# A change to a kernel

A Trainium2 kernel in raw Bass. Each change is traced through the code before it is run; then its result is given, and at the end why.

## The inputs

From the reference program:

~~~python
kernel_name = 'mk_gnn_resnorm_d2_gnn_r8_6b7390'
~~~

The reference program's inputs, by name, type and shape:

~~~text
x: float32 [1250, 512]
src: int32 [21250]
dst: int32 [21250]
edge_weight: float32 [21250]
node_vec1: float32 [1250, 1]
L0_gnn_f_w1: float32 [64, 16]
L0_gnn_f_b1: float32 [16]
L0_gnn_f_w2: float32 [16, 16]
L0_gnn_f_b2: float32 [16]
L0_gnn_s1_w: float32 [4, 16, 512]
L0_gnn_s1_b: float32 [4, 512]
L0_gnn_b1_w: float32 [4, 16, 512]
L0_gnn_b1_b: float32 [4, 512]
L0_gnn_wq: float32 [4, 512, 512]
L0_gnn_bq: float32 [4, 512]
L0_gnn_wk: float32 [4, 512, 512]
L0_gnn_bk: float32 [4, 512]
L0_gnn_wv: float32 [4, 512, 512]
L0_gnn_bv: float32 [4, 512]
L0_gnn_wo: float32 [4, 512, 512]
L0_gnn_bo: float32 [4, 512]
L0_gnn_s2_w: float32 [4, 16, 512]
L0_gnn_s2_b: float32 [4, 512]
L0_gnn_b2_w: float32 [4, 16, 512]
L0_gnn_b2_b: float32 [4, 512]
L0_gnn_m_w1: float32 [4, 512, 512]
L0_gnn_m_b1: float32 [4, 512]
L0_gnn_m_w2: float32 [4, 512, 512]
L0_gnn_m_b2: float32 [4, 512]
L1_gnn_weight: float32 [512, 512]
~~~

## The kernel

This version passes the check below. Parts that the changes do not touch are left out, as marked.

~~~python
from contextlib import ExitStack
import concourse.bass as bass
from concourse import mybir
ALU = mybir.AluOpType
ACT = mybir.ActivationFunctionType
AX = mybir.AxisListType
F32 = mybir.dt.float32
F32R = mybir.dt.float32r
BF16 = mybir.dt.bfloat16
F16 = mybir.dt.float16
I32 = mybir.dt.int32
P = 128
N = 1250
NT = -(-N // P)
NP = NT * P
LAST = N - (NT - 1) * P
D = 512
KT = D // P
H = 4
DH = D // H
LAYERS = 4
C16 = 16
# ... lines 23 to 27 left out
GK = 3
GE = GK * P
NG = -(-E // GE)
WIN = 28
SLOT = 128
CHUNK_G = 4
# ... lines 34 to 36 left out
UNROLL_G = 2 * CHUNK_G
# ... lines 38 to 42 left out
SLOTS = 6
STACK = SLOTS * C16 + 4
MB2_AT = 5
AHEAD_PIECES = KT + 2
S1, S2, B1, B2, BV, BO, MB2 = range(7)
KINDS, CKINDS = 7, 4
BIAS_ROWS = 3 * LAYERS * KT
BIG = 3.0e38
COND_PART = (0, 0, 0, 1, 1, 2)
WEIGHT_PART = (0, 1, 2, 0, 1, 0)
# ... lines 53 to 65 stand in the diff
TURN = (6.28125, 2029.0 / 2 ** 20, TWO_PI - 6.28125 - 2029.0 / 2 ** 20)
MAGIC = 1.5 * 2 ** 23
PI_IN = 3.1415925
# ... lines 69 to 79 left out
QKO = KT
MLP1 = QKO + 3 * H
MLP2 = MLP1 + KT
# ... lines 83 to 88 left out
PER = dict(
# ... lines 90 to 99 left out
    piece_hi=4 * H + 2 * KT, piece_split=4 * H + 2 * KT, pads_zero=3,
    bias_cur=1,
)
def build(nc, T, out):
    ctx = ExitStack()
    with ctx:
        def sb(name, shape, dt, c=ctx):
            return c.enter_context(nc.sbuf_tensor(name, shape, dt))
        def sem(name):
            return ctx.enter_context(nc.semaphore(name))
        w_dram = nc.dram_tensor("w_table", [NT, P, N], F32).ap()
        l_dram = nc.dram_tensor("l_table", [NT, P, N], F32).ap()
        w_stack = nc.dram_tensor("w_stack", [SLOTS, C16, CKINDS, LAYERS, D], BF16).ap()
        b_stack = nc.dram_tensor("b_stack", [3, KINDS, LAYERS, D], BF16).ap()
        ident = sb("ident", [P, P], F32)
        cstack = sb("cstack", [STACK, NP], BF16)
        stacks = sb("stacks_sb", [STACK, KINDS - 1, D], BF16)
# ... lines 117 to 124 left out
        drop = sb("drop", [P, 1], F32)
        nmax = sb("nmax", [P, 4], F32)
# ... lines 127 to 152 stand in the diff
            x0 = sb("x0", [P, NT, D], F32, fin)
        with ExitStack() as tables:
            CW = sb("CW", [P, 2, NT, N], F32, tables)
# ... lines 156 to 176 left out
        with ExitStack() as prep:
            rest_of_weights = sb("rest_of_weights", [P, V_HEAD], F32, prep)
            with ExitStack() as load:
                iota_i = sb("iota_i", [P, NP], I32, load)
# ... lines 181 to 197 left out
        with ExitStack() as fin:
            z_hi = sb("z_hi", [P, NT, D], F32R, fin)
            z_lo = sb("z_lo", [P, NT, D], F32R, fin)
        v_hi = sb("v_hi", [P, NT, D], F32R)
# ... lines 202 to 207 stand in the diff
                wpart = sb("wpart", [P, 3, NG, GK], BF16, prep)
        with ExitStack() as prep:
            row_part += [sb(f"row_part{i}", [KINDS + CKINDS * C16, LAYERS * D], BF16, prep) for i in (1, 2)]
            bias_rows = sb("bias_rows", [BIAS_ROWS, P], F32, prep)
# ... lines 212 to 218 left out
        with ExitStack() as prep:
# ... lines 220 to 222 left out
            iota_h = sb("iota_h", [P, NP], F16, prep)
# ... lines 224 to 228 left out
        prob = sb("prob", [P, 3, NP], F32)
        ps = ctx.enter_context(nc.psum_tensor("ps", [P, 8 * 512], F32))
        def bank(b, lo=0, hi=512):
            return ps[:, b * 512 + lo:b * 512 + hi]
        S = {name: sem(name) for name in PER}
        piece_in = [sem(f"piece_in{i}") for i in range(2)]
# ... lines 235 to 246 stand in the diff
        a_dist, a_onehot = sem("a_dist"), sem("a_onehot")
        e_win, e_parts, e_onehot, e_sum, e_count, e_chain = (sem(n) for n in ("e_win", "e_parts", "e_onehot", "e_sum", "e_count", "e_chain"))
        g_chain, g_onehot, g_sum = (sem(n) for n in ("g_chain", "g_onehot", "g_sum"))
# ... lines 250 to 256 stand in the diff
        fvar, x0_bn = sem("fvar"), sem("x0_bn")
        pool_passed, dve_passed, act_passed = sem("pool_passed"), sem("dve_passed"), sem("act_passed")
        z_ready, z_hi_done, z_split, pad_zero = (sem(n) for n in ("z_ready", "z_hi_done", "z_split", "pad_zero"))
# ... lines 260 to 266 stand in the diff
            return 7 if name in LATE_VALUES else (4, 7)[JOBS.index(name) % 2]
        def qk_bank(h, c):
# ... lines 269 to 271 left out
        def nt(t):
            return slice(t * P, (t + 1) * P)
        def y_tile(t):
            return yT[:, t, 0], yT[:, t, 1]
        def y_cols(k, lo, hi):
            return yT[:, lo // P:hi // P, 0, k, :], yT[:, lo // P:hi // P, 1, k, :]
        NCHUNKS = ((0, 512), (512, 1024), (1024, NP))
        def round_view(PT, n, r):
            b = bank(5 + n % 2)
            if r == 2:
                return (PT[:, 8:10, :].rearrange("p d (j c) -> p j d c", j=2),
                        b.rearrange("p (j d c) -> p j d c", j=2, d=2))
            j, d = ROUNDS[r][0]
            return PT[:, d:d + 4, j * P:(j + 1) * P], b.rearrange("p (d c) -> p d c", d=4)
        def pieces(h, g, r):
# ... lines 287 to 290 left out
            if r == 3 and g == 0:
                return [QKO + 3 * h + 2]
# ... lines 293 to 298 stand in the diff
                return raw, wv_hi[:, n, :], wv_lo[:, n, :]
            if n >= MLP1:
                which, t = divmod(n - MLP1, KT)
                return raw, mw_hi[which][:, t, :], mw_lo[which][:, t, :]
            what = (n - QKO) % 3
            if what == 2:
                return raw, wo_hi[:], wo_lo[:]
            return raw.rearrange("p (t n) -> p t n", t=KT), wqk_hi[:, what], wqk_lo[:, what]
        def store(sp, j):
            n = P if j < NT - 1 else LAST
            sp.wait_ge(res_ready, j + 1)
            sp.dma_start(out[j * P:j * P + n, :], res[0:n, j % 2, :]).then_inc(stored[j % 2], 16)
# ... lines 311 to 318 stand in the diff
                sp.dma_start(dst[0:FULL_G, :], src[0:rows].rearrange("(g e) -> g e", e=GE)).then_inc(loaded, 16)
# ... lines 320 to 328 stand in the diff
            for k, name in enumerate(("s1_w", "s2_w", "b1_w", "b2_w")):
                rows = slice(KINDS + k * C16, KINDS + (k + 1) * C16)
                sp.dma_start(row_raw[rows, :].rearrange("j (l d) -> j l d", l=LAYERS),
                             T["L0_gnn_" + name].rearrange("l j d -> j l d")).then_inc(rows_in, 16)
# ... lines 333 to 340 stand in the diff
            sp.wait_ge(row_parts, 3)
            for i, part in enumerate(WEIGHT_PART):
                for k in range(CKINDS):
                    sp.dma_start(w_stack[i, :, k].rearrange("j l d -> j (l d)"),
                                 row_part[part][KINDS + k * C16:KINDS + (k + 1) * C16, :]).then_inc(stack_out, 16)
            for part in range(3):
                sp.dma_start(b_stack[part].rearrange("k l d -> k (l d)"), row_part[part][0:KINDS, :]).then_inc(stack_out, 16)
            def load_stacks(l, w, b, loaded):
                sp.dma_start(stacks[0:SLOTS * C16, w, :],
                             w_stack[:, :, w, bass.ds(l, 1), :].rearrange("i j k o d -> (i j) k (o d)")).then_inc(loaded, 16)
                sp.dma_start(stacks[SLOTS * C16:SLOTS * C16 + 3, b, :],
                             b_stack[:, b, bass.ds(l, 1), :].rearrange("i k o d -> i k (o d)")).then_inc(loaded, 16)
            def start_rows(l):
# ... lines 354 to 385 stand in the diff
            sp.wait_ge(tables_done, 1)
            for i in range(3):
# ... lines 388 to 400 stand in the diff
            def layer(l, ahead):
                sp.wait_ge(S["m2_ready"], START + l * NT)
                load_stacks(l, slice(S2, CKINDS, 2), slice(S2, CKINDS, 2), stacks2_in)
                sp.dma_start(stacks[SLOTS * C16:SLOTS * C16 + 3, MB2_AT:MB2_AT + 1, :],
                             b_stack[:, MB2:KINDS, bass.ds(l, 1), :].rearrange("i k o d -> i k (o d)")).then_inc(stacks2_in, 16)
# ... lines 406 to 438 left out
        def _(pool):
            pool.memset(src_i[:], -1).then_inc(pre_set, 1)
            pool.memset(nil[:], 0.0).then_inc(iota_set, 1)
            pool.memset(ident[:], 0.0).then_inc(iota_set, 1)
            pool.iota(iota_i[:], [[1, NP]], base=0, channel_multiplier=0).then_inc(iota_set, 1)
# ... lines 444 to 461 stand in the diff
            def link(m):
# ... lines 463 to 501 stand in the diff
                pool.tensor_copy(cparts[:, :, 3, :], c32[:, 1]).then_inc(cond_parts, 1)
                link(pool.tensor_copy(cparts[:, :, 4, :], c32[:, 1]))
                pool.wait_ge(cond_parts, 1)
                link(pool.tensor_tensor(c32[:, 1], c32[:, 1], cparts[:, :, 3, :], ALU.subtract))
                pool.tensor_copy(cparts[:, :, 5, :], c32[:, 1]).then_inc(cond_parts, 1)
# ... lines 507 to 516 stand in the diff
                with pool.If(flag < 1):
                    pool.wait_ge(e_win, c + 1)
# ... lines 519 to 528 left out
            def layer(l, ahead):
# ... lines 530 to 540 left out
                def rest(n, after=0):
                    wait("piece_hi", after * PER["piece_hi"] + n + 1)
                    raw, hi, lo = piece_parts(n)
                    pool.tensor_tensor(lo, raw, hi.bitcast(F32), ALU.subtract).then_inc(S["piece_split"], 1)
# ... lines 545 to 553 left out
                    wait("h_relu", 0)
                    settled()
# ... lines 556 to 561 stand in the diff
                settled()
                for b in range(3):
                    pool.memset(prob[:, b, N:NP], 0.0).then_inc(S["pads_zero"], 1)
# ... lines 565 to 598 left out
            for n in range(2 * NT):
                i = n % 4
                pool.wait_ge(fstats, n + 1)
                pool.tensor_scalar(rs[:, i:i + 1], mv[:, i, 1:2], EPS, None, ALU.add).then_inc(fvar, 1)
                pool.wait_ge(fvar, n + 1)
                pool.tensor_tensor(rs[:, i:i + 1], rs[:, i:i + 1], half[:], ALU.pow).then_inc(frstd, 1)
# ... lines 605 to 612 stand in the diff
            def biases():
                act.wait_ge(bias_turned, 1)
                act.activation(bias_all[:].rearrange("p k l t -> p (k l t)"), bank(7, 0, BIAS_ROWS), ACT.Copy)\
                   .then_inc(bias_copied, 1)
            def row_hi(i):
                if i == 0:
                    act.wait_ge(rows_in, 16 * (KINDS + CKINDS))
                else:
                    act.wait_ge(rchain, i)
# ... lines 622 to 629 stand in the diff
            def silu(i):
                lo, hi = NCHUNKS[i]
                act.wait_ge(hraw, i + 1)
                act.activation(hcond[:, lo:hi], ps[0:C16, (6 + i % 2) * 512:(6 + i % 2) * 512 + hi - lo], ACT.Silu, bias=f_b1[:, 0:1])\
                   .then_inc(hsilu, 1)
            def cond_copy():
                act.wait_ge(cond_raw, 1)
                raw = bank(7, 0, NT * C16).rearrange("p (t c) -> p t c", c=C16)
                act.activation(c32[:, 0], raw, ACT.Copy).then_inc(cond_hi, 1)
                act.activation(cparts[:, :, 0:3, :], raw.unsqueeze(2).to_broadcast([P, NT, 3, C16]), ACT.Copy).then_inc(cond_hi, 1)
            def cond_stack():
                act.wait_ge(cond_turned, 1)
# ... lines 642 to 651 stand in the diff
                for work in between.get(n, ()):
                    work()
                if n % UNROLL_G == DVE_GROUP:
# ... lines 655 to 670 left out
            def log_counts(n):
                t = L_ORDER[n]
                act.activation(CW[:, 0, t, :], CW[:, 0, t, :], ACT.Ln, bias=tiny[:]).then_inc(mask_ln, 1)
                act.wait_ge(mask_ln, 2 * n + 1)
                if n >= 2:
                    act.wait_ge(mask_done, n - 1)
                act.activation(lneg[:, n % 2, :], CW[:, 0, t, :], ACT.Relu, bias=drop[:], scale=ABSENT / 40).then_inc(mask_ln, 1)
            def layer(l, ahead):
                def wait(name, n):
                    act.wait_ge(S[name], START + l * PER[name] + n)
                def y_hi_(n, after=0):
                    t = n % NT
                    wait("y_turned", after * PER["y_turned"] + n + 1)
                    if l == 0 and n < NT and not after:
                        weights_stored(t)
                    act.activation(y_tile(t)[0], bank(5 + n % 2).rearrange("p (k c) -> p k c", k=KT),
                                   ACT.Copy).then_inc(S["y_hi"], 1)
# ... lines 688 to 694 stand in the diff
                        at += hi - lo
                    m.then_inc(S["qk_hi"], 1)
# ... lines 697 to 736 left out
                def piece_hi(n, after=0):
# ... lines 738 to 746 left out
                    raw, hi, _ = piece_parts(n)
# ... lines 748 to 753 left out
                wait("m2_ready", 0)
                wait("bias_cur", 1)
# ... lines 756 to 761 stand in the diff
                        for n in ACT_L_AT.get(t, ()):
                            log_counts(n)
# ... lines 764 to 831 left out
            for j in range(NT):
                for r, (lo, hi) in enumerate(WT_ROUNDS):
# ... lines 834 to 837 left out
                    act.activation(WT_hi[:, j % 2, lo:hi, :], bank(5 + n % 2, 0, (hi - lo) * P).rearrange("p (k c) -> p k c", c=P),
                                   ACT.Copy).then_inc(wt_hi_done, 1)
        @block.vector
# ... lines 841 to 857 stand in the diff
            dve.tensor_copy(ef[:, 2, :], dst_i[:]).then_inc(dst_cast, 1)
            dve.wait_ge(dst_cast, 1)
            link(dve.tensor_reduce(gcol[:, 0:1], ef[:, 2, :], AX.X, ALU.min))
            link(dve.tensor_scalar(gcol[:, 0:1], gcol[:, 0:1], float(N - WIN), None, ALU.min))
            dve.tensor_scalar(ef[:, 1, :], ef[:, 2, :], gcol[:, 0:1], None, ALU.subtract).then_inc(off_made, 1)
            dve.wait_ge(off_made, 1)
            dve.tensor_reduce(gcol[:, 1:2], ef[:, 1, :], AX.X, ALU.max).then_inc(off_made, 1)
            cols = GK * NG
# ... lines 866 to 880 left out
            link(dve.tensor_copy(parts[2], wres[:]))
            turned(2, 3).then_inc(eplan, 1)
            link(dve.tensor_reduce(viol[:], grow[:, 1, :], AX.X, ALU.max))
# ... lines 884 to 889 stand in the diff
                                  iota_h[:, 0:WIN].unsqueeze(1).unsqueeze(1).to_broadcast([P, CHUNK_G, GK, WIN]),
# ... lines 891 to 896 left out
            flag = dve.value_load(grow_i[0:1, NG:NG + 1], min_val=0, max_val=1)
            with dve.If(flag < 1):
                window(0, slice(0, CHUNK_G))
                for j in range(AHEAD):
                    for b in range(GK if j == DVE_GROUP else GK - 1):
# ... lines 902 to 908 stand in the diff
                dve.wait_ge(S["bn_done"], START + t + 1)
                dve.bn_aggr(mv[:, t, :], bn[:, t % 2, :]).then_inc(S["stats_ready"], 1)
            def groups(i):
                for j in range(UNROLL_G):
                    dve.wait_ge(e_sum, START + i * UNROLL_G + j + 1)
                    base = dve.value_load(grow_i[0:1, bass.ds(i * UNROLL_G + j, 1)], min_val=0, max_val=N - WIN)
                    sums = ps[:, (j % 2) * 3 * 512:(j % 2) * 3 * 512 + NT * SLOT].rearrange("p (t s) -> p t s", s=SLOT)
                    sums = sums[:, :, 0:4 * WIN].rearrange("p t (k w) -> p k t w", k=4)
                    counts = CW[:, 0, :, bass.ds(base, WIN)]
                    weights = CW[:, 1, :, bass.ds(base, WIN)]
                    at = START + i * 3 * UNROLL_G + 3 * j
                    ahead = bass.ds(i * UNROLL_G + j + AHEAD, 1)
                    dve.wait_ge(e_chain, at)
                    dve.tensor_tensor(weights, weights, sums[:, 1], ALU.add).then_inc(e_chain, 1)
                    dve.wait_ge(e_count, START + i * UNROLL_G + j)
                    dve.tensor_tensor(counts, counts, sums[:, 0], ALU.add).then_inc(e_count, 1)
                    dve.wait_ge(e_chain, at + 1)
                    dve.tensor_tensor(weights, weights, sums[:, 2], ALU.add).then_inc(e_chain, 1)
                    sources(j + AHEAD, 0, ahead)
                    dve.wait_ge(e_chain, at + 2)
                    dve.tensor_tensor(weights, weights, sums[:, 3], ALU.add).then_inc(e_chain, 1)
                    sources(j + AHEAD, 1, ahead)
                    if (j + AHEAD) % UNROLL_G == DVE_GROUP:
                        sources(j + AHEAD, 2, ahead)
                    if j == 0:
# ... lines 934 to 948 stand in the diff
                with dve.Fori(0, NT) as s:
                    with dve.Fori(0, NG) as g:
                        for b in range(GK):
                            step = s * NG * GK + g * GK + b
# ... lines 953 to 963 left out
                            for k in range(2):
                                dst = CW[:, k, bass.ds(s, 1), :].rearrange("p o n -> p (o n)")
# ... lines 966 to 968 left out
            def log_table(n):
                t = L_ORDER[n]
                dve.wait_ge(mask_ln, 2 * n + 2)
                dve.scalar_tensor_tensor(out=CW[:, 0, t, :], in0=CW[:, 0, t, :], scalar=1.0 / SCALE, in1=lneg[:, n % 2, :],
                                         op0=ALU.mult, op1=ALU.subtract).then_inc(mask_done, 1)
# ... lines 974 to 1002 left out
            def layer(l, ahead):
# ... lines 1004 to 1049 left out
                def pt_lo_(h, g, r):
# ... lines 1051 to 1053 left out
                    lo, _ = round_view(PT_lo, n, r)
# ... lines 1055 to 1077 left out
                for t in range(2, NT):
# ... lines 1079 to 1081 left out
                        center(t + 2)
                    y_lo_(t)
# ... lines 1084 to 1090 stand in the diff
                    elif t == 3:
                        stats(NT - 1)
# ... lines 1093 to 1176 left out
            def first(l, step):
# ... lines 1178 to 1181 left out
                else:
                    center(step)
                    y_lo_(step - 2)
                    norm(step)
# ... lines 1186 to 1193 stand in the diff
            def flink(m):
                fn[0] += 1
# ... lines 1196 to 1260 left out
        def _(pe):
            def mm(o, a, b, start, stop):
                return pe.matmul(o, a, b, start=start, stop=stop)
# ... lines 1264 to 1268 left out
            cols = GK * NG
            def turn_edges(kind, b):
                for k in range(GK):
                    at = b * 512 + k * NG
# ... lines 1273 to 1282 left out
            pe.wait_ge(off_made, 2)
            for i in range(2):
# ... lines 1285 to 1301 stand in the diff
                    o = bank(7, t * C16, (t + 1) * C16)
                    mm(o, hcond[:, nt(t)], f_w2[:], True, False)
                    m = mm(o, f_one[:], f_b2[:], False, True)
                m.then_inc(cond_raw, 1)
            def turn_cond():
                pe.wait_ge(cond_parts, 2)
                for t in range(NT):
# ... lines 1309 to 1315 stand in the diff
                for work in between.get(n, ()):
                    work()
                with pe.If(flag < 1):
# ... lines 1319 to 1326 left out
                    for s in range(NT):
                        for b in range(GK):
                            at = (n % 2) * 3 * 512 + s * SLOT
# ... lines 1330 to 1334 left out
            with pe.Else():
                with pe.Fori(0, NT) as s:
                    with pe.Fori(0, NG) as g:
                        for b in range(GK):
                            step = s * NG * GK + g * GK + b
# ... lines 1340 to 1415 left out
                def values(t):
                    wait("y_split", t + 1)
                    job_bank_free(f"v{t}")
                    if t == 0:
                        wait("piece_split", QKO)
                    o = bank(job_bank(f"v{t}"))
                    mm(o, cstack[:, nt(t)], stacks[:, BV, :], True, False)
                    for k in range(KT):
                        m = mm3(o, yT[:, t, 0, k, :], yT[:, t, 1, k, :], wv_hi[:, k, :], wv_lo[:, k, :], False, k == KT - 1)
                    m.then_inc(S["v_ready"], 1)
# ... lines 1426 to 1676 left out
    T = {name: nc.dram_tensor(f"in_{name}_dram", a.shape, _mybir.dt.from_np(a.dtype), kind="ExternalInput").ap()
         for name, a in arrays.items()}
# ... lines 1679 to 1682 left out
~~~

## The check

Each version is built for the chip and then run in the instruction-level simulator with its race detector on. The run must end, and the outputs must be finite and agree with the reference within bounds. A version can fail by a data race, a semaphore race, a deadlock, NaN or inf, wrong values, a read of memory that it has not written, or a refusal by the build. The simulator fills memory that was never written with NaN and refuses most reads of bytes that still belong to an earlier tile. The race detector takes semaphore waits and drains, with what follows from them, as order. Queue order serves between TensorE's matmuls and transposes, except in the row-tile case below; on another engine it does not order a compute instruction's write after an earlier compute instruction's read, whatever the distance. It also counts as data races, when nothing orders them, two engines on one PSUM bank and 32-partition quadrant, reads included; two matmuls from different row tiles of one tiling mode into one bank and quadrant; and two Pool instructions in which different Q7 cores both read or both write the same 16 partitions, the cores being counted from each operand's start partition. A wait on an engine's compute instruction covers its earlier compute instructions. Most reads of SBUF or PSUM bytes last written under another tensor's name are refused, padding included.

## Change 1, to the kernel above

~~~diff
--- before.py
+++ after.py
@@ -53,13 +53,18 @@
 START = NT
 GAP = NT * N - 8 * NP
 V_HEAD = NT * N - NT * 2 * D
-ZERO_BY_DMA, ZERO_BY_POOL, ZERO_SOURCE = range(7), (7, 8), NT - 1
+ZERO_BY_DMA, ZERO_SOURCE = range(7), NT - 1
+ZERO_BY_POOL = ((1, 7), (1, 8), (0, 9))
+ZERO_BY_ACT = range(9)
 W_PARTS = ((0, 2), (8, 10), (2, 4), (4, 6), (6, 8))
 L_ORDER = (4, 5, 6, 7, 8, 0, 1, 2, 3, 9)
-L_FIRST = 5
-ACT_L_AT = {1: (2,), 2: (3,), 3: (4,), 4: (5, 6), 5: (7,), 6: (8,), 7: (9,)}
-DVE_L_AT = {2: (2, 3), 3: (4,), 4: (5,), 5: (6,), 6: (7,), 7: (8,), 8: (9,)}
-EARLY_STATS = 3
+L_STORE = (0, 0, 1, 1, 2, 3, 3, 3, 3, 3)
+L_STORES = (2, 2, 1, 5)
+QK_STORES = {0: (0,), 1: (1,), 4: (2,)}
+ACT_L_AT = {2: (3,), 3: (4,), 4: (5, 6), 5: (7,), 6: (8,), 7: (9,)}
+DVE_L_AT = {2: (3,), 3: (4,), 4: (5,), 5: (6,), 6: (7,), 7: (8,), 8: (9,)}
+EARLY_STATS = 5
+HALF = NP // 2
 DVE_GROUP = 0
 ACT_GROUPS = tuple(j for j in range(8) if j != DVE_GROUP)
 TWO_PI = 6.283185307179586
@@ -127,26 +132,26 @@
         rsum = sb("rsum", [P, 4], F32)
         rinv = sb("rinv", [P, 4], F32)
         rnorm = sb("rnorm", [P, 8], F32)
-        f_w1 = sb("f_w1", [64, C16], F32)
+        f_w1 = sb("f_w1", [P, C16], F32)
         f_w2 = sb("f_w2", [C16, C16], F32)
         f_b1 = sb("f_b1", [C16, 1], F32)
         f_b2 = sb("f_b2", [1, C16], F32)
         f_one = sb("f_one", [1, P], F32)
-        fcol = sb("fcol", [64, 3], F32)
-        fcol_i = sb("fcol_i", [64, 1], I32)
+        fcol = sb("fcol", [P, 3], F32)
+        fcol_i = sb("fcol_i", [P, 1], I32)
         with ExitStack() as prep:
             row_raw = sb("row_raw", [KINDS + CKINDS * C16, LAYERS * D], F32, prep)
             row_part = [sb("row_part0", [KINDS + CKINDS * C16, LAYERS * D], BF16, prep)]
         piece = sb("piece", [P, 2, D], F32)
         wqk_hi = sb("wqk_hi", [P, 2, KT, DH], F32R)
+        with ExitStack() as prep:
+            wqk_raw = sb("wqk_raw", [P, 2, KT, DH], F32, prep)
         wqk_lo = sb("wqk_lo", [P, 2, KT, DH], F32R)
         with ExitStack() as prep:
-            sin_a = sb("sin_a", [64, NP], F32, prep)
-            with ExitStack() as after_sines:
-                c32 = sb("c32", [P, 2, NT, C16], F32, after_sines)
-                cparts = sb("cparts", [P, NT, SLOTS, C16], BF16, after_sines)
-            sin_b = sb("sin_b", [64, NP], F32, prep)
-            sin_c = sb("sin_c", [64, NP], F32, prep)
+            sin_a = sb("sin_a", [P, HALF], F32, prep)
+            sin_b = sb("sin_b", [P, HALF], F32, prep)
+            c32 = sb("c32", [P, 2, NT, C16], F32, prep)
+            cparts = sb("cparts", [P, NT, SLOTS, C16], BF16, prep)
             hcond = sb("hcond", [C16, NP], F32, prep)
         x = sb("x", [P, NT, D], F32)
         with ExitStack() as fin:
@@ -202,6 +207,8 @@
         v_lo = sb("v_lo", [P, NT, D], F32R)
         with ExitStack() as start_of_layer:
             wv_hi = sb("wv_hi", [P, KT, D], F32R, start_of_layer)
+            with ExitStack() as prep:
+                wv_raw = sb("wv_raw", [P, KT, D], F32, prep)
             wv_lo = sb("wv_lo", [P, KT, D], F32R, start_of_layer)
             with ExitStack() as prep:
                 eT = sb("eT", [P, 4, GK, NG + UNROLL_G], F32, prep)
@@ -235,12 +242,12 @@
         stacks1_in, stacks2_in, bo_in = sem("stacks1_in"), sem("stacks2_in"), sem("bo_in")
         noise_in, f_in, bias_in, x_in, src_in, weight_in, dst_in = (
             sem(n) for n in ("noise_in", "f_in", "bias_in", "x_in", "src_in", "weight_in", "dst_in"))
-        pre_set, rows_in, rchain, row_parts, stack_out, stack_set = (
-            sem(n) for n in ("pre_set", "rows_in", "rchain", "row_parts", "stack_out", "stack_set"))
+        pre_set, rows_in, rchain, row_parts, stack_out, stack_set, ones_set = (
+            sem(n) for n in ("pre_set", "rows_in", "rchain", "row_parts", "stack_out", "stack_set", "ones_set"))
         pchain, dchain, f_set, sin_ready, emb_ready, hraw, hsilu = (
             sem(n) for n in ("pchain", "dchain", "f_set", "sin_ready", "emb_ready", "hraw", "hsilu"))
-        cond_raw, cond_hi, cond_parts, cond_turned, cstack_set, iota_set = (
-            sem(n) for n in ("cond_raw", "cond_hi", "cond_parts", "cond_turned", "cstack_set", "iota_set"))
+        cond_raw, cond_hi, cond_parts, cond_turned, cstack_set, iota_set, iota_cast = (
+            sem(n) for n in ("cond_raw", "cond_hi", "cond_parts", "cond_turned", "cstack_set", "iota_set", "iota_cast"))
         zero_source, zero_dma, zero_pool, zero_act = (sem(n) for n in ("zero_source", "zero_dma", "zero_pool", "zero_act"))
         src_cast, off_made, dst_cast, edges_turned, bias_turned, bias_copied, eplan = (
             sem(n) for n in ("src_cast", "off_made", "dst_cast", "edges_turned", "bias_turned", "bias_copied", "eplan"))
@@ -250,7 +257,7 @@
         tables_done, mask_ln, mask_done = (sem(n) for n in ("tables_done", "mask_ln", "mask_done"))
         w_stored = [sem(f"w_stored{i}") for i in range(len(W_PARTS))]
         x0_in = sem("x0_in")
-        l_stored1, l_stored2 = sem("l_stored1"), sem("l_stored2")
+        l_stored = [sem(f"l_stored{i}") for i in range(len(L_STORES))]
         l_in = [sem(f"l_in{i}") for i in range(LBUFS)]
         lw_in, lw_turned, lw_hi_done, lw_split = (sem(n) for n in ("lw_in", "lw_turned", "lw_hi_done", "lw_split"))
         fchain, fstats, frstd, x1_ready, x1_turned, x1_hi, x1_split = (sem(n) for n in ("fchain", "fstats", "frstd", "x1_ready", "x1_turned", "x1_hi", "x1_split"))
@@ -260,7 +267,7 @@
         wt_in = [sem(f"wt_in{i}") for i in range(3)]
         wt_turned, wt_hi_done, wt_split, agg_ready, agg_added, res_ready = (sem(n) for n in ("wt_turned", "wt_hi_done", "wt_split", "agg_ready", "agg_added", "res_ready"))
         stored = [sem(f"stored{i}") for i in range(2)]
-        counted = [*S.values(), e_sum, e_chain, e_count, g_chain, a_dist, a_onehot]
+        counted_groups = [e_sum, e_chain, e_count, g_chain, a_dist, a_onehot]
         def t_bank(n):
             return 5 + n % 2
         def job_bank(name):
@@ -293,6 +300,8 @@
             if r == 1 and 0 < g < 3 and h < H - 1:
                 return [QKO + 3 * (h + 1) + g - 1]
             return []
+        def first_raw(n):
+            return wv_raw[:, n, :] if n < QKO else wqk_raw[:, n - QKO]
         def piece_parts(n):
             raw = piece[:, n % 2, :]
             if n < QKO:
@@ -311,8 +320,6 @@
         block = ctx.enter_context(nc.Block())
         @block.sync
         def _(sp):
-            for s in counted:
-                sp.sem_inc(s, START)
             sp.wait_ge(pre_set, 2)
             rows = FULL_G * GE
             for dst, src, loaded in ((src_i[:], T["src"], src_in), (dst_i[:], T["dst"], dst_in), (ef[:, 3, :], T["edge_weight"], weight_in)):
@@ -320,9 +327,21 @@
                 sp.dma_start(dst[FULL_G:NG, 0:TAIL_E], src[rows:E].rearrange("(o e) -> o e", o=1)).then_inc(loaded, 16)
             sp.dma_start(dst_i[FULL_G:NG, TAIL_E:GE],
                          T["dst"][E - (GE - TAIL_E):E].rearrange("(o e) -> o e", o=1)).then_inc(dst_in, 16)
+            for s in counted_groups:
+                sp.sem_inc(s, START)
             sp.wait_ge(zero_source, 1)
             for t in ZERO_BY_DMA:
                 sp.dma_start(CW[:, 1, t, :], CW[:, 1, ZERO_SOURCE, :]).then_inc(zero_dma, 16)
+            zeros = CW[:, 1, ZERO_SOURCE, :].bitcast(BF16)
+            sp.dma_start(stacks[0:SLOTS * C16, CKINDS:KINDS - 1, :],
+                         zeros[0:SLOTS * C16, 0:(KINDS - 1 - CKINDS) * D].rearrange("p (k d) -> p k d", d=D)).then_inc(stack_set, 16)
+            sp.dma_start(stacks[SLOTS * C16:STACK, S2 + 1:KINDS - 1, :],
+                         zeros[SLOTS * C16:STACK, 0:(KINDS - 2 - S2) * D].rearrange("p (k d) -> p k d", d=D)).then_inc(stack_set, 16)
+            sp.wait_ge(ones_set, 1)
+            sp.dma_start(stacks[SLOTS * C16:STACK, S1:S2 + 1, :],
+                         cstack[SLOTS * C16:STACK, 0:2 * D].rearrange("p (k d) -> p k d", d=D)).then_inc(stack_set, 16)
+            for s in S.values():
+                sp.sem_inc(s, START)
             for i, name in enumerate(("L0_gnn_bq", "L0_gnn_bk", "L0_gnn_m_b1")):
                 rows = slice(i * LAYERS * KT, (i + 1) * LAYERS * KT)
                 sp.dma_start(bias_rows[rows, :], T[name].rearrange("l (t p) -> (l t) p", p=P)).then_inc(bias_in, 16)
@@ -333,8 +352,10 @@
             for k, name in enumerate(("s1_b", "s2_b", "b1_b", "b2_b", "bv", "bo", "m_b2")):
                 sp.dma_start(row_raw[k:k + 1, :], T["L0_gnn_" + name].rearrange("(o l) d -> o (l d)", o=1)).then_inc(rows_in, 16)
             sp.wait_ge(f_set, 2)
-            sp.dma_start(sin_a[:, 0:N], T["node_vec1"].rearrange("n o -> o n").broadcast_to([64, N])).then_inc(noise_in, 16)
-            sp.dma_start(f_w1[:], T["L0_gnn_f_w1"]).then_inc(f_in, 16)
+            noise = T["node_vec1"].rearrange("n o -> o n")
+            for i, (lo, hi) in enumerate(((0, HALF), (HALF, N))):
+                sp.dma_start(sin_a[i * 64:(i + 1) * 64, 0:hi - lo], noise[:, lo:hi].broadcast_to([64, hi - lo])).then_inc(noise_in, 16)
+                sp.dma_start(f_w1[i * 64:(i + 1) * 64, :], T["L0_gnn_f_w1"]).then_inc(f_in, 16)
             sp.dma_start(f_b1[:], T["L0_gnn_f_b1"].rearrange("(c o) -> c o", o=1)).then_inc(f_in, 16)
             sp.dma_start(f_w2[:], T["L0_gnn_f_w2"]).then_inc(f_in, 16)
             sp.dma_start(f_b2[:], T["L0_gnn_f_b2"].rearrange("(o c) -> o c", o=1)).then_inc(f_in, 16)
@@ -354,32 +375,30 @@
                 load_stacks(l, slice(S1, CKINDS, 2), slice(S1, BV + 1, 2), stacks1_in)
             def load_bo(l):
                 sp.dma_start(bo_rows[:], T["L0_gnn_bo"][bass.ds(l, 1), :].broadcast_to([P, D])).then_inc(bo_in, 16)
-            def load_piece(l, n):
-                sp.wait_ge(S["piece_split"], START + l * PER["piece_split"] + n - 1)
-                dst = piece[:, n % 2, :]
+            def piece_rows(l, n):
                 if QKO <= n < MLP1:
                     h, what = divmod(n - QKO, 3)
                     if what < 2:
                         w = T[("L0_gnn_wq", "L0_gnn_wk")[what]]
-                        src = w[bass.ds(l, 1), :, h * DH:(h + 1) * DH].rearrange("o (t p) n -> p (o t) n", p=P)
-                        dst = dst.rearrange("p (t n) -> p t n", t=KT)
-                    else:
-                        src = T["L0_gnn_wo"][bass.ds(l, 1), h * DH:(h + 1) * DH, :].rearrange("o p n -> p (o n)")
-                else:
-                    name, t = ("L0_gnn_wv", n) if n < QKO else (("L0_gnn_m_w1", n - MLP1) if n < MLP2 else ("L0_gnn_m_w2", n - MLP2))
-                    src = T[name][bass.ds(l, 1), t * P:(t + 1) * P, :].rearrange("o p n -> p (o n)")
-                sp.dma_start(dst, src).then_inc(piece_in[n % 2], 16)
-            sp.wait_ge(stack_set, 4)
+                        return w[bass.ds(l, 1), :, h * DH:(h + 1) * DH].rearrange("o (t p) n -> p (o t) n", p=P)
+                    return T["L0_gnn_wo"][bass.ds(l, 1), h * DH:(h + 1) * DH, :].rearrange("o p n -> p (o n)")
+                name, t = ("L0_gnn_wv", n) if n < QKO else (("L0_gnn_m_w1", n - MLP1) if n < MLP2 else ("L0_gnn_m_w2", n - MLP2))
+                return T[name][bass.ds(l, 1), t * P:(t + 1) * P, :].rearrange("o p n -> p (o n)")
+            def load_piece(l, n):
+                sp.wait_ge(S["piece_split"], START + l * PER["piece_split"] + n - 1)
+                dst = piece[:, n % 2, :]
+                if QKO <= n < MLP1 and (n - QKO) % 3 < 2:
+                    dst = dst.rearrange("p (t n) -> p t n", t=KT)
+                sp.dma_start(dst, piece_rows(l, n)).then_inc(piece_in[n % 2], 16)
+            sp.wait_ge(stack_set, 16 * 3)
             sp.wait_ge(stack_out, 16 * (SLOTS * CKINDS + 3))
             start_rows(0)
-            for n in range(4):
-                load_piece(0, n)
+            for n in range(AHEAD_PIECES):
+                sp.dma_start(first_raw(n), piece_rows(0, n)).then_inc(piece_in[n % 2], 16)
             sp.wait_ge(cond_turned, 1)
             sp.dma_start(x[:, 0:NT - 1, :], T["x"][0:(NT - 1) * P, :].rearrange("(t p) d -> p t d", p=P)).then_inc(x_in, 16)
             sp.wait_ge(f_set, 3)
             sp.dma_start(x[0:LAST, NT - 1, :], T["x"][(NT - 1) * P:N, :]).then_inc(x_in, 16)
-            for n in range(4, AHEAD_PIECES):
-                load_piece(0, n)
             def store_weights(i):
                 lo, hi = W_PARTS[i]
                 sp.dma_start(w_dram[lo:hi].rearrange("t p n -> p t n"), CW[:, 1, lo:hi, :]).then_inc(w_stored[i], 16)
@@ -388,13 +407,11 @@
                 store_weights(i)
             for n, t in enumerate(L_ORDER):
                 sp.wait_ge(mask_done, n + 1)
-                sp.dma_start(l_dram[t], CW[:, 0, t, :]).then_inc(l_stored1 if n < L_FIRST else l_stored2, 16)
-                if n == 1:
-                    store_weights(3)
-                if n == L_FIRST - 1:
-                    store_weights(4)
-            sp.wait_ge(l_stored1, 16 * L_FIRST)
-            sp.wait_ge(l_stored2, 16 * (NT - L_FIRST))
+                sp.dma_start(l_dram[t], CW[:, 0, t, :]).then_inc(l_stored[L_STORE[n]], 16)
+                if n in (1, 2):
+                    store_weights(n + 2)
+            for i, count in enumerate(L_STORES):
+                sp.wait_ge(l_stored[i], 16 * count)
             for i in range(LBUFS):
                 sp.dma_start(Lr[:, i, 0:N], l_dram[i]).then_inc(l_in[i], 16)
             load_bo(0)
@@ -444,18 +461,19 @@
             pool.wait_ge(iota_set, 2)
             pool.affine_select(out=ident[:], in_=ident[:], pattern=[[-1, P]], compare_op=ALU.not_equal,
                                fill=1.0, base=0, channel_multiplier=1).then_inc(iota_set, 1)
-            for t in ZERO_BY_POOL:
-                pool.memset(CW[:, 1, t, :], 0.0).then_inc(zero_pool, 1)
-            pool.iota(fcol_i[0:32, :], [[0, 1]], base=1, channel_multiplier=1).then_inc(iota_set, 1)
+            for half_, t in ZERO_BY_POOL:
+                pool.memset(CW[:, half_, t, :], 0.0).then_inc(zero_pool, 1)
             pool.wait_ge(zero_pool, len(ZERO_BY_POOL))
-            pool.wait_ge(iota_set, 5)
-            pool.iota(fcol_i[32:64, :], [[0, 1]], base=1, channel_multiplier=1).then_inc(iota_set, 1)
-            pool.wait_ge(iota_set, 6)
+            pool.memset(cstack[SLOTS * C16:STACK, :], 1.0).then_inc(ones_set, 1)
+            pool.wait_ge(ones_set, 1)
+            for i in range(4):
+                pool.iota(fcol_i[32 * i:32 * i + 32, :], [[0, 1]], base=1, channel_multiplier=1).then_inc(iota_set, 1)
+                pool.wait_ge(iota_set, 5 + i)
             pool.memset(half[:], -0.5).then_inc(iota_set, 1)
             pool.memset(tiny[:], 2.0 ** -60).then_inc(iota_set, 1)
             pool.memset(drop[:], ABSENT / 40).then_inc(iota_set, 1)
             pool.memset(f_one[:], 1.0).then_inc(iota_set, 1)
-            pool.memset(sin_a[:, N:NP], 0.0).then_inc(f_set, 1)
+            pool.memset(sin_a[:, N - HALF:HALF], 0.0).then_inc(f_set, 1)
             pool.wait_ge(iota_set, 4)
             pool.tensor_copy(ident_b[:], ident[:]).then_inc(iota_set, 1)
             link_n = [0]
@@ -463,39 +481,10 @@
                 link_n[0] += 1
                 m.then_inc(pchain, 1)
                 pool.wait_ge(pchain, link_n[0])
-            def scaled(out, in_, by, op=ALU.mult):
-                link(pool.tensor_scalar(out, in_, by, None, op))
-            def phase():
-                pool.wait_ge(noise_in, 16)
-                pool.wait_ge(f_set, 2)
-                scaled(fcol[:, 0:1], fcol_i[:], TWO_PI / 16.0)
-                scaled(sin_a[:], sin_a[:], fcol[:, 0:1])
-                scaled(sin_b[:], sin_a[:], 1.0 / TWO_PI)
-                scaled(sin_b[:], sin_b[:], fcol[:, 1:2], ALU.add)
-            def turns():
-                scaled(sin_b[:], sin_b[:], MAGIC, ALU.add)
-                scaled(sin_b[:], sin_b[:], -MAGIC, ALU.add)
-            def less(c):
-                scaled(sin_c[:], sin_b[:], -c)
-                link(pool.tensor_tensor(sin_a[:], sin_a[:], sin_c[:], ALU.add))
-            def bounded():
-                scaled(sin_a[:], sin_a[:], fcol[:, 2:3], ALU.add)
-                scaled(sin_a[:], sin_a[:], PI_IN, ALU.min)
-                pool.tensor_scalar(sin_a[:], sin_a[:], -PI_IN, None, ALU.max).then_inc(sin_ready, 1)
-            def constants():
-                pool.memset(stacks[0:SLOTS * C16, CKINDS:KINDS - 1, :], 0.0).then_inc(stack_set, 1)
-                pool.wait_ge(stack_set, 1)
-                pool.memset(cstack[SLOTS * C16:STACK, :], 1.0).then_inc(stack_set, 1)
-                pool.memset(stacks[SLOTS * C16:STACK, S1:S2 + 1, :], 1.0).then_inc(stack_set, 1)
-                pool.memset(stacks[SLOTS * C16:STACK, S2 + 1:KINDS - 1, :], 0.0).then_inc(stack_set, 1)
-                pool.wait_ge(stack_set, 4)
-            def row_rest(i):
-                pool.wait_ge(row_parts, i + 1)
-                pool.tensor_tensor(row_raw[:], row_raw[:], row_part[i][:], ALU.subtract).then_inc(rchain, 1)
             def first_rest(n):
                 pool.wait_ge(S["piece_hi"], START + n + 1)
-                raw, hi, lo = piece_parts(n)
-                pool.tensor_tensor(lo, raw, hi.bitcast(F32), ALU.subtract).then_inc(S["piece_split"], 1)
+                _, hi, lo = piece_parts(n)
+                pool.tensor_tensor(lo, first_raw(n), hi.bitcast(F32), ALU.subtract).then_inc(S["piece_split"], 1)
             def cond_rest():
                 pool.wait_ge(cond_hi, 2)
                 link(pool.tensor_tensor(c32[:, 1], c32[:, 0], cparts[:, :, 0, :], ALU.subtract))
@@ -507,10 +496,7 @@
             def last_x():
                 pool.wait_ge(cond_turned, 1)
                 pool.memset(x[:, NT - 1, :], 0.0).then_inc(f_set, 1)
-            between = {1: (constants, phase), 2: (lambda: row_rest(0), turns), 3: (lambda: less(TURN[0]),),
-                       4: (lambda: row_rest(1),), 5: (lambda: less(TURN[1]),), 6: (lambda: less(TURN[2]), bounded),
-                       7: (lambda: first_rest(0), lambda: first_rest(1)), 10: (cond_rest,),
-                       11: (lambda: first_rest(2), lambda: first_rest(3)), 12: (last_x, lambda: first_rest(4), lambda: first_rest(5))}
+            between = {6: (cond_rest,), 9: (last_x,)}
             pool.wait_ge(eplan, 2)
             flag = pool.value_load(grow_i[0:1, NG:NG + 1], min_val=0, max_val=1)
             for c in range(NCH):
@@ -556,6 +542,10 @@
                 pool.tensor_copy(bias[:], bias_all[:, :, bass.ds(l, 1), :].rearrange("p k o t -> p k (o t)")).then_inc(S["bias_cur"], 1)
                 for t in range(NT - 1 if l else 0, NT):
                     rsqrt(t)
+                    if l == 0 and t == EARLY_STATS - 1:
+                        pool.wait_ge(tables_done, 1)
+                        for n in range(AHEAD_PIECES):
+                            first_rest(n)
                 wait("y_turned", NT)
                 if l == 0:
                     pool.wait_ge(mask_done, NT)
@@ -605,8 +595,12 @@
         @block.scalar
         def _(act):
             act.wait_ge(iota_set, 1)
-            for t in range(NT):
+            for t in ZERO_BY_ACT:
                 act.activation(CW[:, 0, t, :], nil[:].to_broadcast([P, N]), ACT.Copy).then_inc(zero_act, 1)
+                if t == 0:
+                    act.wait_ge(iota_set, 3)
+                    act.activation(iota_h[:], iota_i[:], ACT.Copy).then_inc(iota_cast, 1)
+            act.wait_ge(iota_cast, 1)
             def distance(group, q):
                 act.activation(dist[:, q % 2, :], iota_h[:], ACT.Abs, bias=eT[:, 0, GK - 1, group:group + 1], scale=-1.0)\
                    .then_inc(a_dist, 1)
@@ -622,8 +616,8 @@
                 act.activation(row_part[i][:], row_raw[:], ACT.Copy).then_inc(row_parts, 1)
             def first_hi(n):
                 act.wait_ge(piece_in[n % 2], 16 * (n // 2 + 1))
-                raw, hi, _ = piece_parts(n)
-                act.activation(hi, raw, ACT.Copy).then_inc(S["piece_hi"], 1)
+                _, hi, _ = piece_parts(n)
+                act.activation(hi, first_raw(n), ACT.Copy).then_inc(S["piece_hi"], 1)
             def sines():
                 act.wait_ge(sin_ready, 1)
                 act.activation(sin_a[:], sin_a[:], ACT.Sin).then_inc(emb_ready, 1)
@@ -642,10 +636,9 @@
                 for b, lo, hi in ((6, 0, 8 * P), (7, 8 * P, NP)):
                     act.activation(cstack[0:SLOTS * C16, lo:hi], bank(b).bitcast(BF16)[0:SLOTS * C16, 0:hi - lo], ACT.Copy)\
                        .then_inc(cstack_set, 1)
-            between = {2: (biases,), 3: (lambda: row_hi(0),), 9: (lambda: row_hi(1),), 17: (lambda: row_hi(2),),
-                       24: (lambda: first_hi(0), lambda: first_hi(1)), 28: (sines,), 29: (lambda: silu(0), lambda: silu(1)),
-                       32: (lambda: silu(2),), 35: (cond_copy,), 41: (lambda: first_hi(2), lambda: first_hi(3)), 43: (cond_stack,),
-                       47: (lambda: first_hi(4), lambda: first_hi(5))}
+            between = {4: (biases,), 6: (lambda: row_hi(0),), 12: (sines,), 14: (lambda: silu(0), lambda: silu(1)), 17: (lambda: silu(2),),
+                       20: (cond_copy,), 22: (lambda: row_hi(1),), 28: (lambda: row_hi(2),), 31: (cond_stack,),
+                       **{44 + 2 * n: (lambda n=n: first_hi(n),) for n in range(AHEAD_PIECES)}}
             act.wait_ge(eplan, 2)
             flag = act.value_load(grow_i[0:1, NG:NG + 1], min_val=0, max_val=1)
             for n in range(NG):
@@ -688,7 +681,8 @@
                 def qk_hi_(h, c):
                     wait("qk_ready", GROUPS * h + c + 1)
                     if l == 0 and h == 0:
-                        act.wait_ge(l_stored1, 16 * L_FIRST)
+                        for i in QK_STORES.get(c, ()):
+                            act.wait_ge(l_stored[i], 16 * L_STORES[i])
                     b, at = qk_bank(h, c), 0
                     for i, lo, hi in QK_PARTS[c]:
                         m = act.activation((q_hi, k_hi)[i][:, lo:hi], bank(b, at, at + hi - lo), ACT.Identity, bias=bias[:, i, h:h + 1])
@@ -756,6 +750,8 @@
                 for t in range(1, NT):
                     if t > 1:
                         y_hi_(t)
+                    elif l == 0:
+                        log_counts(2)
                     for name in JOBS_AT.get(t, ()):
                         job_hi(name)
                     if l == 0:
@@ -841,17 +837,17 @@
         def _(dve):
             dve.memset(ef[:, 3, :], 0.0).then_inc(pre_set, 1)
             dve.memset(CW[:, 1, ZERO_SOURCE, :], 0.0).then_inc(zero_source, 1)
-            dve.memset(fcol[0:32, 1:3], 0.0)
-            dve.memset(fcol[32:64, 1:2], 0.25)
-            dve.memset(fcol[32:64, 2:3], TWO_PI / 4).then_inc(f_set, 1)
+            for i in (0, 64):
+                dve.memset(fcol[i:i + 32, 1:3], 0.0)
+                dve.memset(fcol[i + 32:i + 64, 1:2], 0.25)
+                m = dve.memset(fcol[i + 32:i + 64, 2:3], TWO_PI / 4)
+            m.then_inc(f_set, 1)
             dve.memset(eT[:], -1.0).then_inc(dchain, 1)
             link_n = [1]
             def link(m):
                 link_n[0] += 1
                 m.then_inc(dchain, 1)
                 dve.wait_ge(dchain, link_n[0])
-            dve.wait_ge(iota_set, 3)
-            link(dve.tensor_copy(iota_h[:], iota_i[:]))
             dve.wait_ge(src_in, 32)
             dve.tensor_copy(ef[:, 0, :], src_i[:]).then_inc(src_cast, 1)
             dve.wait_ge(dst_in, 48)
@@ -884,6 +880,7 @@
             link(dve.tensor_copy(grow_i[:, 0:NG], grow[:, 0, :]))
             dve.tensor_scalar(grow_i[:, NG:NG + 1], viol[:], float(WIN), None, ALU.is_ge).then_inc(eplan, 1)
             dve.wait_ge(eplan, 2)
+            dve.wait_ge(iota_cast, 1)
             def window(c, first):
                 off = eT[:, 1, :, first].rearrange("p b g -> p g b")
                 dve.tensor_tensor(win[:, c, :, 0, :].rearrange("p (g b) w -> p g b w", b=GK),
@@ -902,7 +899,7 @@
                         sources(j, b, slice(j, j + 1))
             dve.wait_ge(zero_source, 1)
             dve.wait_ge(zero_pool, len(ZERO_BY_POOL))
-            dve.wait_ge(zero_act, NT)
+            dve.wait_ge(zero_act, len(ZERO_BY_ACT))
             dve.wait_ge(zero_dma, 16 * len(ZERO_BY_DMA))
             def first_stats(t):
                 dve.bn_stats(bn[:, t % 2, :], x[:, t, :]).then_inc(S["bn_done"], 1)
@@ -934,15 +931,37 @@
                         window(1, bass.ds(i * UNROLL_G + CHUNK_G, CHUNK_G))
                     if j == CHUNK_G:
                         window(0, bass.ds(i * UNROLL_G + UNROLL_G, CHUNK_G))
+            def angles():
+                dve.wait_ge(noise_in, 32)
+                dve.wait_ge(f_set, 2)
+                dve.wait_ge(iota_set, 8)
+                link(dve.tensor_scalar(fcol[:, 0:1], fcol_i[:], TWO_PI / 16.0, None, ALU.mult))
+                link(dve.tensor_scalar(sin_a[:], sin_a[:], fcol[:, 0:1], None, ALU.mult))
+                link(dve.tensor_scalar(sin_b[:], sin_a[:], 1.0 / TWO_PI, None, ALU.mult))
+                link(dve.tensor_scalar(sin_b[:], sin_b[:], fcol[:, 1:2], None, ALU.add))
+                link(dve.tensor_scalar(sin_b[:], sin_b[:], MAGIC, None, ALU.add))
+                link(dve.tensor_scalar(sin_b[:], sin_b[:], -MAGIC, None, ALU.add))
+                for c in TURN:
+                    link(dve.scalar_tensor_tensor(out=sin_a[:], in0=sin_b[:], scalar=-c, in1=sin_a[:], op0=ALU.mult, op1=ALU.add))
+                link(dve.tensor_scalar(sin_a[:], sin_a[:], fcol[:, 2:3], PI_IN, ALU.add, ALU.min))
+                dve.tensor_scalar(sin_a[:], sin_a[:], -PI_IN, None, ALU.max).then_inc(sin_ready, 1)
+            def row_rest(i):
+                dve.wait_ge(row_parts, i + 1)
+                dve.tensor_tensor(row_raw[:], row_raw[:], row_part[i][:], ALU.subtract).then_inc(rchain, 1)
+            def early_stats():
+                dve.wait_ge(x_in, 32)
+                for t in range(EARLY_STATS):
+                    first_stats(t)
+            between = {1: (angles,), 2: (lambda: row_rest(0),), 3: (lambda: row_rest(1),), NG // UNROLL_G - 1: (early_stats,)}
+            for i in range(NG // UNROLL_G - 1):
+                for work in between.get(i, ()):
+                    work()
+                with dve.If(flag < 1):
+                    groups(i)
+            for work in between[NG // UNROLL_G - 1]:
+                work()
             with dve.If(flag < 1):
-                with dve.Fori(0, NG // UNROLL_G - 1) as i:
-                    groups(i)
-            dve.wait_ge(x_in, 32)
-            for t in range(EARLY_STATS):
-                first_stats(t)
-            with dve.If(flag < 1):
-                with dve.Fori(NG // UNROLL_G - 1, NG // UNROLL_G) as i:
-                    groups(i)
+                groups(NG // UNROLL_G - 1)
                 dve.wait_ge(e_chain, START + 3 * NG)
                 dve.wait_ge(e_count, START + NG)
             with dve.Else():
@@ -1084,7 +1103,7 @@
                     if t + 2 < NT:
                         norm(t + 2)
                     if l == 0:
-                        if t + 3 < NT:
+                        if EARLY_STATS <= t + 3 < NT:
                             stats(t + 3)
                         for n in DVE_L_AT.get(t, ()):
                             log_table(n)
@@ -1186,8 +1205,8 @@
             for step in range(4):
                 first(0, step)
                 if step in (1, 2):
-                    first_stats(EARLY_STATS + step - 1)
                     log_table(step - 1)
+            log_table(2)
             for l in range(LAYERS):
                 layer(l, l < LAYERS - 1)
             fn = [0]
@@ -1285,17 +1304,23 @@
                 at = 2 * 512 + cols + i * NG
                 m = pe.transpose(ps[0:1, at:at + NG], gcol[:, i:i + 1], ident[0:NG, 0:NG])
             m.then_inc(edges_turned, 1)
-            pe.wait_ge(bias_in, 48)
-            pe.transpose(bank(7, 0, BIAS_ROWS), bias_rows[:], ident[0:BIAS_ROWS, 0:BIAS_ROWS]).then_inc(bias_turned, 1)
+            def turn_biases():
+                pe.wait_ge(bias_in, 48)
+                pe.transpose(bank(7, 0, BIAS_ROWS), bias_rows[:], ident[0:BIAS_ROWS, 0:BIAS_ROWS]).then_inc(bias_turned, 1)
             def hidden_cond(i):
                 lo, hi = NCHUNKS[i]
                 if i == 0:
-                    pe.wait_ge(f_in, 16 * 4)
+                    pe.wait_ge(f_in, 16 * 5)
                     pe.wait_ge(emb_ready, 1)
                     pe.wait_ge(bias_copied, 1)
                 elif i == 2:
                     pe.wait_ge(hsilu, 1)
-                mm(ps[0:C16, (6 + i % 2) * 512:(6 + i % 2) * 512 + hi - lo], f_w1[:], sin_a[:, lo:hi], True, True).then_inc(hraw, 1)
+                for half_ in range(2):
+                    left, right = max(lo, half_ * HALF), min(hi, (half_ + 1) * HALF)
+                    if left < right:
+                        rows, at = slice(half_ * 64, half_ * 64 + 64), (6 + i % 2) * 512 - lo
+                        m = mm(ps[0:C16, at + left:at + right], f_w1[rows, :], sin_a[rows, left - half_ * HALF:right - half_ * HALF], True, True)
+                m.then_inc(hraw, 1)
             def make_cond():
                 pe.wait_ge(hsilu, 3)
                 for t in range(NT):
@@ -1309,7 +1334,8 @@
                     o = bank(6 + t // 8).bitcast(BF16)[0:SLOTS * C16, (t % 8) * P:(t % 8 + 1) * P]
                     m = pe.transpose(o, cparts[:, t].rearrange("p s c -> p (s c)"), ident_b[:])
                 m.then_inc(cond_turned, 1)
-            between = {29: (lambda: hidden_cond(0), lambda: hidden_cond(1)), 31: (lambda: hidden_cond(2),), 34: (make_cond,), 42: (turn_cond,)}
+            between = {3: (turn_biases,), 12: (lambda: hidden_cond(0), lambda: hidden_cond(1)), 15: (lambda: hidden_cond(2),), 18: (make_cond,),
+                       29: (turn_cond,)}
             pe.wait_ge(eplan, 2)
             flag = pe.value_load(grow_i[0:1, NG:NG + 1], min_val=0, max_val=1)
             for n in range(NG):
~~~

### Trace

Step 1. Hunks in order.
- Constants: zeroing of `CW` split anew (DMA 7 tiles of half 1; Pool three tiles; ScalarE tiles 0-8 of half 0); `L_STORES`; `EARLY_STATS = 5`; `HALF = 640`.
- Allocations: `f_w1`, `fcol`, `fcol_i`, `sin_a`, `sin_b` now span 128 partitions; `sin_c` goes; `wqk_raw` and `wv_raw` lie under `wqk_lo` and `wv_lo`.
- Semaphores: `ones_set`, `iota_cast`, `l_stored[0..3]`; `counted` is split.
- SP: `sem_inc` moved; three DMAs fill `stacks` from `CW[:, 1, 9]` and `cstack`; noise in two halves; six first pieces go to raw tensors; stores by `L_STORE`.
- Pool: four `fcol_i` iotas; sine work, row splits and constants removed; `first_rest` moved behind `tables_done`.
- ScalarE: casts `iota_h`; new `between`; `qk_hi_` waits per store set; `log_counts(2)` moved.
- VectorE: `fcol` constants, `angles`, `row_rest`, unrolled groups, five early stats.
- PE: `turn_biases` moved, `hidden_cond` split by half, new `between`.

Step 2. Zeroing counts. Half 1: tiles 0-6 by DMA, 7 and 8 by Pool, 9 by VectorE. Half 0: tiles 0-8 by ScalarE, 9 by Pool. All 20 are covered once. VectorE waits 3 on `zero_pool`, 9 on `zero_act`, 112 on `zero_dma`. Coverage closes.

Step 3. The stack DMAs. The source is `zeros = CW[:, 1, ZERO_SOURCE, :].bitcast(BF16)`, 2500 bf16 columns wide; the first DMA reads columns 0 to 1023, which are fp32 columns 0 to 511, on partitions 0-95. The second reads (7-2-1)*512 bf16 columns if S2 is 1, that is 2048, on partitions 96-99. Both are in bounds, and `sp.wait_ge(zero_source, 1)` orders them after the memset. The third source, `cstack` rows 96-99, columns 0-1023, comes after `ones_set`. Reads of unwritten bytes do not arise.

Does anything hold a later writer of `CW[:, 1, 9]` until these reads finish? In `groups`, `weights = CW[:, 1, :, bass.ds(base, WIN)]` covers all ten tiles, tile 9 included, and the first `tensor_tensor(weights, weights, sums[:, 1], ...)` writes it. VectorE waits on the zeroing before that are `zero_source`, `zero_pool`, `zero_act` and `zero_dma` at 16*7. The stack DMAs increment `stack_set` instead. The only printed `stack_set` wait is on SP, `sp.wait_ge(stack_set, 16 * 3)`, much later.

Can `zero_dma` stand for them? They are issued after the seven zero DMAs, so completion of the earlier ones says nothing of the later. The Trainium skill, "DMA: Bandwidth & Descriptors", also states that completion is not FIFO per issuing engine. The PE chain towards `e_sum` printed here waits on `off_made` and `eplan`; `turn_biases`, with its `bias_in` wait, is at n = 3, after the sums of groups 0 to 2. `angles`, with its `noise_in` wait, comes at i = 1, after all eight adds of `groups(0)`. So a VectorE write and a DMA read of the same bytes are unordered wherever a window in that group falls in columns 0-511 of tile 9 (or 0-1023 for rows 96-99). The base is a run-time value, but 1250 columns offer few bases outside. This is a data race, unless a left-out line orders it.

Step 4. `hidden_cond` on PE. HALF is 640. Trip 0: lo 0, hi 512; half 0 gives 0-512, half 1 gives max(0,640)=640 against 512, skipped. One matmul, rows 0-63, bank 6. Trip 1: lo 512, hi 1024; half 0 gives 512-640, half 1 gives 640-1024. Two matmuls, the first with `f_w1[0:64]`, the second with `f_w1[64:128]`, both into `ps[0:C16, ...]` with base 7*512-512: bank 7 columns 0-127 and 128-511. Trip 2: 1024-1280, half 1 only, bank 6.

In trip 1 the operands start at partitions 0 and 64, K is 64 in both, so these are two row tiles of one tiling mode. Outputs are partitions 0-15, one quadrant, one bank. Is there a wait between them? The loop has only `m = mm(...)` and one `m.then_inc(hraw, 1)` after it. The Trainium skill, "PSUM", says two TensorE writes from different row tiles of one tiling mode into one bank and quadrant raise the collision, and that software must order them; the check counts such a pair as a data race and refuses queue order for it. Disjoint columns do not help. This does not depend on inputs: trip 1 always issues the pair, at n = 12. It is a failure.

Trips 0 and 2 share bank 6 across row tiles, but `pe.wait_ge(hsilu, 1)` follows trip 0's evacuation, so that pair is ordered.

Step 5. `angles` operands. `noise_in` 32 matches two DMAs; `f_set` 2 is one Pool and one VectorE increment; `iota_set` 8 is four before the loop (nil, ident, iota_i, affine_select) and four from it. The constants wanted by `wait_ge(iota_set, 5 + i)` agree. The pad `sin_a[:, 610:640]` is set on all rows, and DMA then fills rows 64-127 only to 610 and rows 0-63 to 640, after `f_set`. Bytes are written.

`fcol[32:64]` and `fcol[96:128]` memsets start at quadrant edges. The SBUF operands of the scalar_tensor_tensor all start at partition 0. Legal.

Step 6. Raw pieces. `wv_raw` sits where `wv_lo` will, `wqk_raw` where `wqk_lo` will, shapes equal. `lo = raw - hi` is element for element in place, so each element is read before its own write, and the read is of bytes last written under the raw name. Piece counts: n = 0..5 give three increments on each `piece_in`, and `first_hi` waits 16*(n//2+1). With two DMAs per semaphore in flight the first threshold could be met by mixed increments of n = 0 and n = 2, since `load_piece`'s wait on `piece_split` is gone for these. That makes 16 ambiguous: DMA 0 and DMA 2 both raise `piece_in[0]`, and a wait for 16 can be met by either. This is a second possible refusal, a semaphore race, at n = 44 on ScalarE.

Step 7. `row_rest` on VectorE waits `row_parts`; `row_hi(1)` waits `rchain` 1; groups before i = 2 need n up to 15 plus lookahead on ScalarE, and `row_hi(0)` is at 6, so no cycle shows. `cond_copy` at 20 needs `make_cond` at PE 18; `turn_cond` at 29 needs Pool's `cond_rest` at chunk 6, whose guard `e_win` waits on window lookahead. No closed cycle is visible in printed lines.

Step 8. L stores: n = 0,1 to set 0, n = 2,3 to 1, n = 4 to 2, the rest to 3, five of them. `L_STORES` of (2, 2, 1, 5) matches.

Step 9. Weighing. The row-tile pair of trip 1 is certain on every schedule. The unordered read of `CW[:, 1, 9]` by the stack DMAs against the first group's adds is met earlier, and is nearly certain. Both are data races. The `piece_in` ambiguity is of another kind, but its waits come later, at n = 44. The forecast is a data race reported by the detector.

Verdict before the run: it fails with a data race (chance of passing: 4 in 100).

### Result

The version failed with a data race.

~~~text
RaceCondition: Single-core race (core 0)
WRITE(CW) without proper synchronization with prior op READ(CW) that updates stack_set to 16, but this WRITE only waited on stack_set >= 0. The prior op is SDMA packets on HWDGE queue of SP (qSPDynamicHW) engines 0,1,2,3,4,5,6,7,8,9,10,11,12,13,14,15 (#14 on engine 0).
Prior Instruction I-74 :  SP DMACopy out=[dt.bfloat16@stacks_sb_set+2048:[[3072, 96], [1, 1024]]] in=[dt.bfloat16@CW_set+47500:[[50000, 96], [1, 1024]]] queue=qSPDynamicHW mode=Copy oob_is_err=True cce_op=AluOpType.bypass single_packet=False ant_dge_precooked=False  update:S[stack_set]+=16
Current Instruction I-5070 : DVE TensorTensor out=[dt.float32@CW_set:R[DVE_tmp_5075][[25000, 128], [1250, 10], [1, 28]]] in=[dt.float32@CW_set:R[DVE_tmp_5075][[25000, 128], [1250, 10], [1, 28]], dt.float32@ps_set+28:[[4096, 128], [128, 10], [1, 28]]] op=AluOpType.add  update:S[e_chain]++1
~~~

## Trying a fix

Step 3 found it: I-74 reads `CW` from bf16 47500, tile 9 of half 1; I-5070 adds there without waiting on `stack_set`. VectorE must await all three DMAs, 48. Steps 4 and 6 name two further faults, mended too: trip 1's row tiles and the shared `piece_in` counts.

~~~diff
--- before.py
+++ after.py
@@ -616,5 +616,5 @@
                 act.activation(row_part[i][:], row_raw[:], ACT.Copy).then_inc(row_parts, 1)
             def first_hi(n):
-                act.wait_ge(piece_in[n % 2], 16 * (n // 2 + 1))
+                act.wait_ge(piece_in[n % 2], 16 * (AHEAD_PIECES // 2))
                 _, hi, _ = piece_parts(n)
                 act.activation(hi, first_raw(n), ACT.Copy).then_inc(S["piece_hi"], 1)
@@ -624,5 +624,5 @@
             def silu(i):
                 lo, hi = NCHUNKS[i]
-                act.wait_ge(hraw, i + 1)
+                act.wait_ge(hraw, (1, 3, 4)[i])
                 act.activation(hcond[:, lo:hi], ps[0:C16, (6 + i % 2) * 512:(6 + i % 2) * 512 + hi - lo], ACT.Silu, bias=f_b1[:, 0:1])\
                    .then_inc(hsilu, 1)
@@ -902,4 +902,5 @@
             dve.wait_ge(zero_act, len(ZERO_BY_ACT))
             dve.wait_ge(zero_dma, 16 * len(ZERO_BY_DMA))
+            dve.wait_ge(stack_set, 16 * 3)
             def first_stats(t):
                 dve.bn_stats(bn[:, t % 2, :], x[:, t, :]).then_inc(S["bn_done"], 1)
@@ -1320,6 +1321,7 @@
                     if left < right:
                         rows, at = slice(half_ * 64, half_ * 64 + 64), (6 + i % 2) * 512 - lo
-                        m = mm(ps[0:C16, at + left:at + right], f_w1[rows, :], sin_a[rows, left - half_ * HALF:right - half_ * HALF], True, True)
-                m.then_inc(hraw, 1)
+                        if i == 1 and half_ == 1:
+                            pe.wait_ge(hraw, 2)
+                        mm(ps[0:C16, at + left:at + right], f_w1[rows, :], sin_a[rows, left - half_ * HALF:right - half_ * HALF], True, True).then_inc(hraw, 1)
             def make_cond():
                 pe.wait_ge(hsilu, 3)
~~~

The count 48 includes both reads of `CW` and the `cstack` copy, which needs only Pool's `ones_set`, so no cycle arises. `hraw` now reaches 1, 3 and 4 over the trips, and its wait for 2 separates the row tiles. Each `piece_in` is awaited at 48, all three early loads; load 6 follows the fifth split. The main risk is another fault behind these, in aliased tensors or left-out lines. Chance of passing: 66 in 100.

The patched version passed the check.

The pass confirms the patched version as a whole; it was not run on a chip. The patch cures the race. "must await all three DMAs" holds only because they share `stack_set`: the third reads `cstack`, so that wait is more order than needed. "needs only Pool's `ones_set`" leaves out SP's earlier waits, `zero_source` among them. `first_hi(0)` now awaits three loads. No run tested the `hraw` or `piece_in` hunk alone.

## Why change 1 failed

The rule, from the check, is that waits or drains, with what follows from them, must order a compute write after an earlier DMA's read of the same bytes. Before the change Pool set those rows of `stacks` by memset, so before the adds only the zeroing DMAs read that tile, and VectorE's `zero_dma` wait covered them. The added stack DMAs read it too, and no wait covered those reads. Completion of the zeroing DMAs shows nothing of DMAs issued after them, so a chip is exposed too: a late read could copy nonzero weights into `stacks` (not run).

The trace in hindsight. Step 3 decided it: it named this DMA, this tile, this add and the missing `stack_set` wait.

Two counts are false. Step 3: "all eight adds of `groups(0)`"; eight groups with four adds each make 32. Step 6: "two DMAs per semaphore in flight"; six pieces over two semaphores, issued without a wait between them, make three each. Neither changes its conclusion.

The failing run settles the order only for the first stack DMA. The row-tile pair of step 4 and the `piece_in` ambiguity of step 6 were not reported by any run; the code supports both, and the patched version orders both. Step 7 could speak only for the printed lines, and said so.

To carry over. When a change makes a buffer the source of an added DMA, check that the next compute write of the bytes it reads is ordered after that DMA's own completion. Completion of DMAs issued before it does not give that order.
